# A change to a kernel

A Trainium2 kernel in raw Bass. Each change is traced through the code before it is run; then its result is given, and at the end why.

## The inputs

From the reference program:

~~~python
kernel_name = 'mk_gnn_resnorm_d2_gnn_r8_bd3a6d'
~~~

The reference program's inputs, by name, type and shape:

~~~text
x: float32 [12500, 32]
src: int32 [400000]
dst: int32 [400000]
edge_attr_2: float32 [400000, 2]
edge_attr_3: float32 [400000, 3]
edge_weight: float32 [400000]
L0_gnn_weight: float32 [9, 32, 32]
L0_gnn_root_w: float32 [32, 32]
L0_gnn_root_b: float32 [32]
L1_gnn_w1: float32 [1, 64]
L1_gnn_b1: float32 [64]
L1_gnn_w2: float32 [64, 384]
L1_gnn_b2: float32 [384]
~~~

## The kernel

This version passes the check below. Parts that the changes do not touch are left out, as marked.

~~~python
from contextlib import ExitStack
import concourse.bass as bass
from concourse import mybir
ALU = mybir.AluOpType
ACT = mybir.ActivationFunctionType
F32 = mybir.dt.float32
I32 = mybir.dt.int32
AX_X = mybir.AxisListType.X
P = 128
N = 12500
E = 400000
C = 32
T = E // P
G = 5
U = 5
B = T // (G * U)
TPP = 25
PL = T // TPP
WINDOW = 64
NP, NJ = 125, 100
TW = 6
HID = 64
R = 384
MUL = 8
ROW = 96
EPS = 1e-5
SLOTS = 3
CREDIT = U
SLOT = [u % SLOTS for u in range(U)]
AGO = [u - max(w for w in range(u - U, u) if SLOT[w % U] == SLOT[u]) for u in range(U)]
def back(g, u, k):
    return (g, u - k) if u >= k else (g - 1, u - k + U)
def place(g, u):
    return (g, u) if u < U else (g + 1, u - U)
def done(g, u):
# ... lines 36 to 41 stand in the diff
def build_program(nc, x, src, dst, edge_attr_2, edge_attr_3, edge_weight, weight0, root_w, root_b,
                  w1, b1, w2, b2, out):
    spans_dram = nc.dram_tensor("spans_dram", (PL, TW), F32).ap()
    table_dram = nc.dram_tensor("table_dram", (N, ROW), F32).ap()
    with ExitStack() as whole:
        def sbuf(name, shape, dtype=F32, scope=whole):
            return scope.enter_context(nc.sbuf_tensor(name, shape, dtype))
        keep = {
            "acc": sbuf("acc", [P, 12800]),
            "rel_t": sbuf("rel_t", [P, T]),
            "rho_t": sbuf("rho_t", [P, T, 3]),
            "nodes": sbuf("nodes", [P, NJ * C]),
# ... lines 54 to 67 left out
def unit_edges(array, i, u0, n):
    part = array[bass.ds(i * (U * EDGES) + u0 * EDGES, n * EDGES)]
    return part.rearrange("(u p j) -> p u j", u=n, j=G)
def unit_vectors(array, i, n):
    part = array[bass.ds(i * (U * EDGES), U * EDGES)]
    return part.rearrange("(u p j) c -> p u (j c)", u=U, j=G)
def load_passes(eng, keep):
    return eng.value_load(keep["span_i"][0:1, 0:1], min_val=0, max_val=N - 1) // WINDOW + 1
def start_passes(dve, keep, step, steps):
    dve.tensor_scalar(keep["window"][:, :], keep["iota"][:, :], -float(WINDOW), None, ALU.add)
    dve.tensor_scalar(keep["base_now"][:, :], keep["base_f"][0:1, :], -float(WINDOW), None, ALU.add).then_inc(step, 1)
    dve.wait_ge(step, steps + 1)
    return steps + 1
def next_pass(dve, keep, step, before):
    dve.tensor_scalar(keep["window"][:, :], keep["window"][:, :], float(WINDOW), None, ALU.add)
    dve.tensor_scalar(keep["base_now"][:, :], keep["base_now"][:, :], float(WINDOW), None, ALU.add).then_inc(step, 1)
# ... lines 84 to 87 left out
def load_offsets(nc, keep, first, n=U):
    row = keep["base_i"][0:1, bass.ds(first, n)]
    _, values = nc.values_load_multi_w_load_instructions(row, engines=(mybir.EngineType.DVE,), min_val=0, max_val=N,
                                                         skip_runtime_bounds_check_because="first destinations are node numbers, and clamped to N")
    return values
def load_indices(sp, src, idx, idx_landed, half, i):
    u0, n = ((0, 3), (3, 2))[half]
    sp.dma_start(idx[half][:, :, :], unit_edges(src, i, u0, n)).then_inc(idx_landed[half], 16)
def gather_unit(pool, table, idx, rows, width, u, gathers_begun, rows_landed):
    pool.sem_inc(gathers_begun, 1)
# ... lines 98 to 107 left out
def variance(dve, square, var, link):
    link(dve.tensor_reduce(var, square, AX_X, ALU.add))
    return dve.tensor_scalar(var, var, 1.0 / C, EPS, ALU.mult, ALU.add)
def scale(dve, part, var, approx, half, link):
    link(dve.reciprocal(approx, approx))
    link(dve.tensor_tensor(half, approx, var, ALU.mult))
    link(dve.scalar_tensor_tensor(out=half, in0=half, scalar=-0.5, in1=approx, op0=ALU.mult, op1=ALU.mult))
    link(dve.scalar_tensor_tensor(out=var, in0=half, scalar=1.5, in1=approx, op0=ALU.add, op1=ALU.mult))
    return dve.tensor_tensor(part, part, var.unsqueeze(2).to_broadcast(list(part.shape)), ALU.mult)
def spline_layer(nc, keep, x, src, dst, edge_attr_2, edge_attr_3, weight0, root_w, root_b, spans_dram, table_dram):
    acc, rel_t, rho_t, nodes, ident, base_f, idx = (keep[k] for k in ("acc", "rel_t", "rho_t", "nodes", "ident", "base_f", "idx"))
    K = 9 * C
# ... lines 120 to 125 stand in the diff
            return ctx.enter_context(nc.sbuf_tensor(name, shape, dtype))
        def psum(name, shape):
            return ctx.enter_context(nc.psum_tensor(name, shape, F32))
        def ring(name, shape, dtype=F32, n=SLOTS):
            return [sbuf(f"{name}{k}", shape, dtype) for k in range(n)]
# ... lines 131 to 148 stand in the diff
        bias, ones = sbuf("bias", [1, 4, C]), sbuf("ones", [1, NP])
        mid_r, mid_b, mid_w = sbuf("mid_r", [P, 4]), sbuf("mid_b", [1, 1]), sbuf("mid_w", [CH, 3])
        turned = ring("turned", [P, Q * C], n=2)
        turned_x = [turned[n][:, 0:4 * NP] for n in range(2)]
        count = ring("count", [NP, 2, Q // 2], n=2)
# ... lines 154 to 168 stand in the diff
        rw_turned, rw_ready, x_turned, x_copied = sem("rw_turned"), sem("rw_ready"), sem("x_turned"), sem("x_copied")
        root_ready, root_used = sem("root_ready"), sem("root_used")
        wk_landed, wk_ready = sem("wk_landed"), sem("wk_ready")
        idx_landed = [sem("l0_idx_a_landed"), sem("l0_idx_b_landed")]
        gathers_begun, window_ready, stream_landed, drained = sem("l0_gathers_begun"), sem("l0_window_ready"), sem("stream_landed"), sem("drained")
        rows_landed = [sem(f"l0_rows_landed{n}") for n in range(U)]
        basis_ready, spread_ready, hot_ready, near_ready = sem("basis_ready"), sem("spread_ready"), sem("l0_hot_ready"), sem("near_ready")
        summed, sums_ready, msg_ready, added = sem("summed"), sem("sums_ready"), sem("l0_msg_ready"), sem("l0_added")
        flat_ready, folded, folds_begun = sem("flat_ready"), sem("folded"), sem("folds_begun")
# ... lines 178 to 184 left out
        def _(sp):
# ... lines 186 to 189 left out
            for lo, hi in ROWSPLIT:
                sp.dma_start(dst_i[lo:hi, :], by_batch[lo:hi, :]).then_inc(dst_landed, 16)
# ... lines 192 to 195 left out
            for lo, hi in ROWSPLIT:
                sp.dma_start(nodes[lo:hi, :], by_node[lo:hi, :]).then_inc(nodes_landed, 16)
            for c in range(3):
                sp.dma_start(wk[0:CH, c, 0:C], weight0[3 * c:3 * c + 3].rearrange("k i o -> (k i) o")).then_inc(wk_landed, 16)
            def load_streams(i):
                sp.dma_start(dst_s[:, :, :], unit_edges(dst, i, 0, U)).then_inc(stream_landed, 16)
                sp.dma_start(pos_s[:, :, :], unit_vectors(edge_attr_2, i, 2)).then_inc(stream_landed, 16)
                sp.dma_start(vec_s[:, :, :], unit_vectors(edge_attr_3, i, 3)).then_inc(stream_landed, 16)
            load_streams(0)
# ... lines 205 to 210 left out
            with sp.Fori(0, passes) as p:
                def body(i, after):
                    g = p * B + i
                    for h, (u0, u1) in enumerate(((0, 3), (3, U))):
# ... lines 215 to 220 stand in the diff
            for h in range(2):
                sp.wait_ge(idx_landed[h], passes * (B * 16) + 16)
            sp.wait_ge(stream_landed, passes * (B * 48) + 48)
            sp.sem_inc(drained, 1)
            by_node = table_dram.rearrange("(p j) w -> p (j w)", p=NP)
            for n, (q0, q) in enumerate(PARTS):
                cols = slice(q0 * ROW, (q0 + q) * ROW)
                sp.wait_ge(table_ready, n + 1)
                for lo, hi in ROWSPLIT:
                    sp.dma_start(by_node[lo:hi, cols], table[lo:hi, cols]).then_inc(table_stored, 16)
            sp.wait_ge(table_stored, 32 * CHUNKS)
        @block.gpsimd
        def _(pool):
            pool.memset(ident[:, :], 0.0).then_inc(ident_made, 1)
# ... lines 235 to 245 left out
            with pool.Fori(0, passes * B - 1) as g:
                for u in range(U):
                    pool.wait_ge(spread_ready, done(g, u))
# ... lines 249 to 252 left out
        def _(dve):
            steps = [0]
            def link(ins):
                steps[0] += 1
                ins.then_inc(step, 1)
                dve.wait_ge(step, steps[0])
            dve.memset(rws[:, :], 0.0)
            link(dve.memset(wk[:, :, :], 0.0))
# ... lines 261 to 268 stand in the diff
            blocks = rw[:, :].rearrange("p (q c) -> p q c", c=C)
            link(dve.tensor_tensor(rw[:, :], x_ps[0][:, 0:P], ident[:, :], ALU.add))
            link(dve.tensor_reduce(mid_r[:, :], blocks, AX_X, ALU.add))
            link(dve.tensor_scalar(mid_r[:, :], mid_r[:, :], 1.0 / C, None, ALU.mult))
            dve.tensor_tensor(blocks, blocks, mid_r[:, :].unsqueeze(2).to_broadcast([P, 4, C]), ALU.subtract).then_inc(rw_ready, 1)
            dve.wait_ge(bias_landed, 16)
            link(dve.tensor_reduce(mid_b[:, :], bias[:, 0, :], AX_X, ALU.add))
            link(dve.tensor_scalar(mid_b[:, :], mid_b[:, :], 1.0 / C, None, ALU.mult))
            dve.tensor_tensor(bias[:, :, :], bias[:, :, :], mid_b[:, :].unsqueeze(2).to_broadcast([1, 4, C]), ALU.subtract).then_inc(rw_ready, 1)
            dve.wait_ge(dst_landed, 32)
            by_unit = dst_i.rearrange("p (u e) -> p u e", e=EDGES)
            dve.tensor_reduce(spans[:, 0:U], by_unit, AX_X, ALU.min)
            link(dve.tensor_reduce(span5[:, :], by_unit, AX_X, ALU.max))
# ... lines 282 to 288 stand in the diff
            dve.tensor_tensor(wk[0:CH, :, 0:C], wk[0:CH, :, 0:C], mid_w[:, :].unsqueeze(2).to_broadcast([CH, 3, C]), ALU.subtract).then_inc(wk_ready, 1)
            dve.wait_ge(base_landed, 16)
            first = base_f[:, :].rearrange("e (b w) -> e b w", w=TW)
            link(dve.tensor_reduce(widest[:, :], first[0:1, :, U], AX_X, ALU.max))
# ... lines 293 to 296 left out
            def prepare(g, i):
                def chain(ins, k):
                    ins.then_inc(prep, 1)
                    dve.wait_ge(prep, g * STEPS + k)
                tiles = bass.ds(i * UG, UG)
                rel = rel_t[:, tiles].rearrange("e (u j) -> e u j", j=G)
                pos = pos_s[:, :, :].rearrange("e u (j c) -> e (u j) c", c=2)
                vec = vec_s[:, :, :].rearrange("e u (j c) -> e (u j) c", c=3)
                f = factors[:, :, :].rearrange("e t (c k) -> e t c k", k=3)
                dve.wait_ge(stream_landed, g * 48 + 48)
                dve.tensor_copy(rel, dst_s[:, :, :])
# ... lines 308 to 313 stand in the diff
                chain(dve.tensor_scalar(f[:, :, :, 2], pos, 0.0, None, ALU.max), 3)
                chain(dve.tensor_tensor(f[:, :, :, 1], f[:, :, :, 0], f[:, :, :, 2], ALU.add), 4)
                chain(dve.tensor_scalar(f[:, :, :, 1], f[:, :, :, 1], -1.0, 1.0, ALU.mult, ALU.add), 5)
            def directions(g, i):
# ... lines 318 to 324 stand in the diff
                chain(dve.tensor_tensor(fix[:, :], near[:, :], near[:, :], ALU.mult), 7)
                chain(dve.tensor_tensor(fix[:, :], fix[:, :], length[:, :], ALU.mult), 8)
                chain(dve.tensor_scalar(fix[:, :], fix[:, :], -0.5, 1.5, ALU.mult, ALU.add), 9)
                chain(dve.tensor_tensor(fix[:, :], near[:, :], fix[:, :], ALU.mult), 10)
# ... lines 329 to 337 stand in the diff
                dve.tensor_tensor(hot[s][:, :, :], window_ps.unsqueeze(1).to_broadcast([P, G, WINDOW]),
                                  rel_t[:, bass.ds(i * UG + u * G, G)].unsqueeze(2).to_broadcast([P, G, WINDOW]), ALU.is_equal
                                  ).then_inc(hot_ready, 1)
                dve.wait_ge(basis_ready, done(g, u))
                dve.wait_ge(rows_landed[u], g * (16 * G) + 16 * G)
                dve.tensor_tensor(spread[s][:, :, 0:K].rearrange("e t (k c) -> e t k c", c=C),
                                  basis[s].unsqueeze(3).to_broadcast([P, G, 9, C]),
                                  rows[u][:, :, :].unsqueeze(2).to_broadcast([P, G, 9, C]), ALU.mult).then_inc(spread_ready, 1)
            def add(g, u, offset):
                dve.wait_ge(msg_ready, g + 2)
                dve.wait_ge(added, g * U + (u + CREDIT))
                at = acc[0:C + 1, bass.ds(offset, WINDOW)]
                dve.tensor_tensor(at, at, msg_ps[0:C + 1, u * WINDOW:(u + 1) * WINDOW], ALU.add).then_inc(added, 1)
            dve.sem_inc(summed, CREDIT)
            dve.sem_inc(msg_ready, 1)
            dve.sem_inc(added, CREDIT)
            LAG = 2
            with dve.Fori(0, passes) as p:
                next_pass(dve, keep, step, p * 2 + steps[0])
                dve.tensor_copy(window_ps, keep["window"][:, :]).then_inc(window_ready, 1)
                dve.wait_ge(window_ready, p + 1)
# ... lines 359 to 389 stand in the diff
                ins.then_inc(normal_step, 1)
                dve.wait_ge(normal_step, linked[0])
            for n in range(CHUNKS + 2):
                if n < CHUNKS:
                    b, q = n % 2, PARTS[n][1]
                    agg = agg_ps[b][0:NP, 0:2, 0:(q // 2) * (C + 1)].rearrange("p h (q c) -> p h q c", c=C + 1)
# ... lines 396 to 399 left out
                    dve.tensor_tensor(own.rearrange("p (h q) c -> p h q c", h=2), agg[:, :, :, 0:C],
                                      some.unsqueeze(3).to_broadcast([NP, 2, q // 2, C]), ALU.mult).then_inc(agg_used, 1)
                    dve.wait_ge(agg_used, n + 1)
                    dve.tensor_tensor(part_of(nodes, n), part_of(nodes, n), own, ALU.add).then_inc(centred, 1)
# ... lines 404 to 414 left out
        def _(pe):
            pe.wait_ge(ident_made, 2)
            pe.wait_ge(rw_landed, 64)
            pe.transpose(x_ps[0][:, 0:P], rws[:, :], ident[:, :]).then_inc(rw_turned, 1)
            pe.wait_ge(nodes_landed, 32)
            pe.wait_ge(rw_ready, 3)
            for m in range(len(GROUPS) + 1):
                if m < len(GROUPS):
# ... lines 423 to 425 left out
                    for k in range(steps):
                        last = pe.transpose(x_ps[m % 2][:, k * NP:(k + 1) * NP], nodes[0:NP, (j0 + 4 * k) * C:(j0 + 4 * k + 4) * C], ident[0:NP, 0:NP])
                    last.then_inc(x_turned, 1)
                if m >= 1:
# ... lines 430 to 433 left out
                    pe.matmul(root_ps[n % 2][0:NP, 0:steps * P].rearrange("p (k w) -> p k w", w=P), ones[:, :],
                              bias[:, :, :].rearrange("o q c -> o (q c)").unsqueeze(1).to_broadcast([1, steps, P]), start=True, stop=False,
                              skip_group_check=True)
                    for k in range(steps):
                        last = pe.matmul(root_ps[n % 2][0:NP, k * P:(k + 1) * P], turned_x[n % 2][:, k * NP:(k + 1) * NP], rw[:, :],
# ... lines 439 to 482 stand in the diff
                    body(i, False, False)
                body(B - 1, False, True)
            pe.wait_ge(added, passes * (B * U) + CREDIT)
            pe.sem_inc(adds_done, 1)
            for n, (q0, qn) in enumerate(PARTS):
                if n >= 2:
                    pe.wait_ge(agg_used, n - 1)
                for q in range(qn):
                    h, at = q // (qn // 2), (q % (qn // 2)) * (C + 1)
                    j = q0 + q
                    last = pe.transpose(agg_ps[n % 2][0:NP, h, at:at + C + 1], acc[0:C + 1, j:j + NJ * (NP - 1) + 1:NJ],
                                        ident[0:C + 1, 0:C + 1])
                last.then_inc(agg_turned, 1)
        @block.scalar
        def _(act):
            act.wait_ge(ident_made, 2)
            act.activation(acc[0:C + 1, HALF:], ident[0:C + 1, 64:65].to_broadcast([C + 1, 12800 - HALF]), ACT.Copy).then_inc(acc_zeroed, 1)
            for m in range(len(GROUPS) + 1):
                if m < len(GROUPS):
                    w = GROUPS[m][1] * NP
# ... lines 503 to 505 left out
                    act.activation(turned_x[m % 2][:, 0:w], x_ps[m % 2][:, 0:w], ACT.Copy).then_inc(x_copied, 1)
                if m >= 1:
                    j0, steps = GROUPS[m - 1]
# ... lines 509 to 551 stand in the diff
                    act.activation(sq[n % 2][:, 0:PARTS[n][1], :], part_of(nodes, n), ACT.Square).then_inc(squared, 1)
                if 1 <= n <= CHUNKS:
                    b, q = (n - 1) % 2, PARTS[n - 1][1]
                    act.wait_ge(var_ready, n)
                    act.activation(rootv[b][:, 0:q], var[b][:, 0:q], ACT.Sqrt).then_inc(root_taken, 1)
                if n >= 2:
                    q0, q = PARTS[n - 2]
                    here = table[:, q0 * ROW:(q0 + q) * ROW].rearrange("p (q k w) -> p q k w", k=6, w=16)
                    part = part_of(nodes, n - 2)
                    act.wait_ge(normal, n - 1)
                    act.activation(here[:, :, 0, 0:MUL], part[:, :, 0:MUL], ACT.Copy)
                    by_place = part[:, :, MUL:].rearrange("p q (v o) -> p q o v", o=3)
                    act.activation(here[:, :, 1:4, 0:MUL], by_place, ACT.Copy)
                    act.activation(here[:, :, 4:6, 0:MUL], by_place[:, :, 0:2, :], ACT.Copy).then_inc(table_ready, 1)
            act.wait_ge(agg_turned, CHUNKS)
            act.activation(acc[0:48, 0:HALF], ident[0:48, 64:65].to_broadcast([48, HALF]), ACT.Copy)
def tensor_edges(nc, keep, src, table_dram, edge_weight, w1, b1, w2, b2):
    acc, rel_t, rho_t, ident, idx = keep["acc"], keep["rel_t"], keep["rho_t"], keep["ident"], keep["idx"]
# ... lines 570 to 572 left out
    OUTS = 16 + 3 * MUL
    I17 = 17
    HALF = 16 * I17
    X, Y = 3, G - 3
    with ExitStack() as ctx:
        def sbuf(name, shape, dtype=F32):
            return ctx.enter_context(nc.sbuf_tensor(name, shape, dtype))
        def ring(name, shape, dtype=F32):
            return [sbuf(f"{name}{n}", shape, dtype) for n in range(SLOTS)]
        def psum(name, shape):
            return ctx.enter_context(nc.psum_tensor(name, shape, F32))
# ... lines 584 to 587 left out
        DIST = ((0, 3), (3, U))
        dist = [dist_ab[HID * h:HID * (h + 1), (u - DIST[h][0]) * G * P:(u - DIST[h][0] + 1) * G * P] for u, h in enumerate((0, 0, 0, 1, 1))]
        hidden = ring("hidden", [P, G * P])
        hot = ring("hot1", [P, G, WINDOW])
# ... lines 592 to 601 left out
        sums_ps = [psum(f"sums1_ps{n}", [P, 512]) for n in range(SLOTS)]
        TURN = 320
# ... lines 604 to 614 left out
        along_ready, full_ready, summed, red_ready = sem("along_ready"), sem("full_ready"), sem("l1_summed"), sem("red_ready")
        turned, added = sem("l1_turned"), sem("l1_added")
        block = ctx.enter_context(nc.Block())
        def load_dist(eng, i, h):
            u0, u1 = DIST[h]
# ... lines 620 to 624 left out
        def _(sp):
            for h in range(2):
                sp.sem_inc(idx_landed[h], 16)
# ... lines 628 to 635 left out
            with sp.Fori(0, passes) as p:
                def body(i, after):
                    g = p * B + i
                    for h, (u0, u1) in enumerate(DIST):
                        for u in range(u0, u1):
                            sp.wait_ge(rows_landed[u], (g + 1) * (16 * G))
                        load_indices(sp, src, idx, idx_landed, h, after)
# ... lines 643 to 647 left out
            sp.sem_inc(indices_done, 1)
        @block.gpsimd
        def _(pool):
            pool.sem_inc(prods_ready[1], CREDIT)
            passes = load_passes(pool, keep)
            with pool.Fori(0, passes) as p:
                with pool.Fori(0, B) as i:
                    g = p * B + i
                    for u in range(U):
                        pool.wait_ge(prods_ready[1], g * U + (u - U + 1 + CREDIT))
# ... lines 658 to 661 left out
        def _(act):
            act.activation(acc[0:48, 6400:], ident[0:48, 64:65].to_broadcast([48, 6400]), ACT.Copy).then_inc(acc_clear, 1)
            act.wait_ge(w_landed, 96)
            act.sem_inc(hidden_ready, CREDIT)
            passes = load_passes(act, keep)
            with act.Fori(0, passes) as p:
                act.wait_ge(window_ready, p + 2)
                def body(i, after):
                    g = p * B + i
                    for u in range(U):
                        s = SLOT[u]
                        tiles = bass.ds(i * (U * G) + u * G, G)
                        act.wait_ge(full_ready, freed(g, u))
                        act.activation(rho5[s][:, :, 0:3], rho_t[:, tiles, :], ACT.Copy)
                        act.activation(rho5[s][:, :, 3:5], rho_t[:, tiles, 0:2], ACT.Copy).then_inc(rho_ready, 1)
                        h = 0 if u < DIST[0][1] else 1
                        act.wait_ge(dist_landed[h], (g + 1) * 16)
                        act.wait_ge(radial_ready[1], freed(g, u))
                        act.activation(hidden[s][0:HID, :].rearrange("h (j p) -> h j p", p=P), dist[u].rearrange("h (p j) -> h j p", j=G), ACT.Relu, bias=b1c[HID * h:HID * (h + 1), 0:1],
                                       scale=w1c[HID * h:HID * (h + 1), 0:1]
                                       ).then_inc(hidden_ready, 1)
                        act.wait_ge(summed, freed(g, u))
                        for j in range(G):
                            last = act.activation(hot[s][:, j, :], keep["window"][:, :], ACT.Abs,
                                                  bias=rel_t[:, bass.ds(i * (U * G) + (u * G + j), 1)], scale=-1.0)
                        last.then_inc(apart_ready, 1)
                        act.wait_ge(apart_ready, done(g, u))
                        act.activation(hot[s][:, :, :], hot[s][:, :, :], ACT.Relu, bias=one[:, 0:1], scale=-1.0).then_inc(hot_ready, 1)
                        if u + 1 in (DIST[0][1], DIST[1][1]):
                            act.wait_ge(hidden_ready, done(g, u) + CREDIT)
                            load_dist(act, after, h)
# ... lines 693 to 697 left out
            act.sem_inc(dists_done, 1)
        @block.tensor
        def _(pe):
            pe.wait_ge(w_ready, 1)
            for h in range(2):
                pe.sem_inc(radial_ready[h], CREDIT)
            passes = load_passes(pe, keep)
            def radials(g, u):
                s = SLOT[u]
                pe.wait_ge(hidden_ready, done(g, u) + CREDIT)
                for h, (j0, tiles) in enumerate(((0, X), (X, Y))):
                    pe.wait_ge(prods_ready[h], g * U + (u + CREDIT))
# ... lines 710 to 712 left out
            def sum_edges(g, u):
                s = SLOT[u]
                pe.wait_ge(full_ready, done(g, u) + CREDIT)
                pe.wait_ge(hot_ready, done(g, u))
                pe.wait_ge(added, freed(g, u))
                for j in range(G):
                    for k in range(2):
                        last = pe.matmul(sums_ps[s][k * WINDOW:(k + 1) * WINDOW, 0:HALF], hot[s][:, j, :],
                                         prods[s][:, j, MUL + 16 * k:MUL + 16 * (k + 1), :].rearrange("e o i -> e (o i)"),
                                         start=(j == 0), stop=(j == G - 1))
                last.then_inc(summed, 1)
            def turn(g, u):
                s = SLOT[u]
                pe.wait_ge(red_ready, done(g, u))
                for k in range(2):
                    last = pe.matmul(sums_ps[s][k * 32:(k + 1) * 32, TURN:TURN + WINDOW], red[s][:, :], ident[:, k * WINDOW:(k + 1) * WINDOW],
                                     start=True, stop=True)
                last.then_inc(turned, 1)
            with pe.Fori(0, passes) as p:
                radials(p * B, 0)
                def body(i, first, last):
                    g = p * B + i
                    for u in range(U):
                        if u + 1 < U:
                            radials(g, u + 1)
                        elif not last:
                            radials(g + 1, 0)
                        sum_edges(g, u)
                        if u >= 1 or not first:
                            turn(*back(g, u, 1))
                    if last:
                        turn(g, U - 1)
# ... lines 745 to 749 left out
        def _(dve):
# ... lines 751 to 754 left out
            dve.wait_ge(w_zero, SLOTS + 1)
# ... lines 756 to 760 left out
            K = HID + 1
# ... lines 762 to 771 left out
            dve.wait_ge(w_zero, SLOTS + 2)
            dve.scalar_tensor_tensor(out=pb[:, :, 0:MUL], in0=r11[:, :, :, 0], scalar=k0, in1=pb[:, :, 0:MUL], op0=ALU.mult,
                                     op1=ALU.add).then_inc(w_ready, 1)
            dve.sem_inc(added, CREDIT)
            dve.sem_inc(prods_ready[0], CREDIT)
            dve.sem_inc(full_ready, CREDIT)
            dve.sem_inc(summed, CREDIT)
# ... lines 779 to 781 left out
            def inputs_a(g, i, u):
# ... lines 783 to 785 left out
                dve.wait_ge(rho_ready, done(g, u))
# ... lines 787 to 792 left out
            def inputs_b(g, u):
                s = SLOT[u]
                comp = rows[u][:, :, :].rearrange("e t (k w) -> e t k w", w=16)
                dve.wait_ge(dots_ready, done(g, u))
                dve.tensor_reduce(comp[:, :, 0, MUL:16], dots[:, :, :, :].rearrange("e t o v -> e t v o"), AX_X, ALU.add)
                dve.wait_ge(turns_ready, done(g, u))
                dve.tensor_tensor(comp[:, :, 1:4, MUL:16], turn_a[:, :, :, :], turn_b[:, :, :, :], ALU.subtract).then_inc(inputs_ready, 1)
            def products(g, u, h, first_of=None):
                s = SLOT[u]
                j0, tiles = ((0, X), (X, Y))[h]
                if h == 0:
                    dve.wait_ge(inputs_ready, done(g, u))
                    dve.wait_ge(summed, freed(g, u))
                dve.wait_ge(radial_ready[h], done(g, u) + CREDIT)
# ... lines 807 to 810 left out
                for j in range(tiles):
                    rb = radial[h][:, j, RA:R].rearrange("e (u i) -> e u i", i=16).unsqueeze(2).to_broadcast([P, MUL, 3, 16])
                    last = dve.tensor_tensor(prods[s][:, j0 + j, 16:OUTS, 0:16].rearrange("e (u o) i -> e u o i", o=3), rb,
                                             comp[:, j, 1:4, :].unsqueeze(1).to_broadcast([P, MUL, 3, 16]), ALU.mult)
                last.then_inc(prods_ready[h], 1)
                return offset
            def reduce_along(g, u):
                for h in range(2):
                    dve.wait_ge(prods_ready[h], done(g, u) + CREDIT)
                dve.tensor_reduce(along[:, :, :], prods[SLOT[u]][:, :, 0:MUL, 0:16], AX_X, ALU.add).then_inc(along_ready, 1)
            def spread_along(g, u):
                s = SLOT[u]
                VEC3 = [P, G, MUL, 3]
                dve.wait_ge(along_ready, done(g, u))
# ... lines 825 to 827 left out
            def reduce_sums(g, u):
                s = SLOT[u]
                dve.wait_ge(summed, done(g, u) + CREDIT)
                dve.tensor_reduce(red[s][:, 0:16], sums_ps[s][:, 0:HALF].rearrange("w (o i) -> w o i", i=I17), AX_X, ALU.add
                                  ).then_inc(red_ready, 1)
            def add(g, u, offset):
                dve.wait_ge(turned, done(g, u))
                dve.wait_ge(added, g * U + (u + CREDIT))
                at = acc[0:48, bass.ds(offset, WINDOW)]
                dve.tensor_tensor(at, at, sums_ps[SLOT[u]][0:48, TURN:TURN + WINDOW], ALU.add).then_inc(added, 1)
            with dve.Fori(0, passes) as p:
                next_pass(dve, keep, step, p * 2 + steps)
                dve.sem_inc(window_ready, 1)
                inputs_a(p * B, 0, 0)
                inputs_b(p * B, 0)
                def body(i, first, last):
                    g = p * B + i
                    for u in range(U):
                        if not last or u + 1 < U:
                            gn, un = place(g, u + 1)
                            i_n = place(i, u + 1)[0]
                            ahead = True
                        else:
                            ahead = False
                        offset = products(g, u, 0, i * U + (u - 2) if u >= 2 or not first else None)
                        if ahead:
                            inputs_a(gn, i_n, un)
                        products(g, u, 1)
                        if ahead:
                            inputs_b(gn, un)
                        reduce_along(g, u)
                        if u >= 1 or not first:
                            reduce_sums(*back(g, u, 1))
                        spread_along(g, u)
                        if u >= 2 or not first:
                            add(*back(g, u, 2), offset)
                    if last:
                        ends = load_offsets(nc, keep, B * U - 2, 2)
                        reduce_sums(g, U - 1)
                        add(g, U - 2, ends[0])
                        add(g, U - 1, ends[1])
# ... lines 869 to 873 left out
def tensor_nodes(nc, keep, out):
    acc, nodes, ident = keep["acc"], keep["nodes"], keep["ident"]
    W = 48
    with ExitStack() as ctx:
        def ring(name, shape):
            return [ctx.enter_context(nc.sbuf_tensor(f"{name}{k}", shape, F32)) for k in range(2)]
        def sem(name):
            return ctx.enter_context(nc.semaphore(name))
        agg_ps = [ctx.enter_context(nc.psum_tensor(f"agg1_ps{n}", [P, 2, 512], F32)) for n in range(2)]
# ... lines 883 to 889 left out
        def _(pe):
            for n, (q0, qn) in enumerate(PARTS):
                if n >= 2:
                    pe.wait_ge(taken, n - 1)
                for q in range(qn):
                    h, at = q // (qn // 2), (q % (qn // 2)) * W
                    j = q0 + q
                    last = pe.transpose(agg_ps[n % 2][0:NP, h, at:at + W], acc[0:W, j:j + NJ * (NP - 1) + 1:NJ], ident[0:W, 0:W])
                last.then_inc(turned, 1)
        @block.vector
        def _(dve):
            steps = [0]
            def link(ins):
                steps[0] += 1
                ins.then_inc(step, 1)
                dve.wait_ge(step, steps[0])
            for n in range(CHUNKS + 2):
                if n < CHUNKS:
# ... lines 908 to 911 left out
                    for h in range(2):
                        agg = agg_ps[b][0:NP, h, 0:half * W].rearrange("p (q k c) -> p q k c", k=3, c=16)[:, :, 0:3:2, :]
                        part = part_of(nodes, n)[:, h * half:(h + 1) * half, :].rearrange("p q (k c) -> p q k c", c=16)
                        last = dve.tensor_tensor(part, part, agg, ALU.add)
                    last.then_inc(taken, 1)
# ... lines 917 to 921 left out
                if 1 <= n <= CHUNKS:
# ... lines 923 to 926 left out
                    variance(dve, sq[b][:, 0:q, :], var[b][:, 0:q], link).then_inc(var_ready, 1)
                if n >= 2:
                    b, q = n % 2, PARTS[n - 2][1]
                    dve.wait_ge(root_taken, n - 1)
                    scale(dve, part_of(nodes, n - 2), var[b][:, 0:q], rootv[b][:, 0:q], mean[b][:, 0:q], link).then_inc(result, 1)
        @block.scalar
        def _(act):
# ... lines 934 to 942 left out
        def _(sp):
            by_node = out.rearrange("(p j) c -> p (j c)", p=NP)
            for n, (q0, q) in enumerate(PARTS):
                cols = slice(q0 * C, (q0 + q) * C)
                sp.wait_ge(result, n + 1)
                for lo, hi in ROWSPLIT:
                    sp.dma_start(by_node[lo:hi, cols], nodes[lo:hi, cols]).then_inc(stored, 16)
# ... lines 950 to 967 left out
~~~

## The check

Each version is built for the chip and then run in the instruction-level simulator with its race detector on. The run must end, and the outputs must be finite and agree with the reference within bounds. A version can fail by a data race, a semaphore race, a deadlock, NaN or inf, wrong values, a read of memory that it has not written, or a refusal by the build. The simulator fills memory that was never written with NaN and refuses most reads of bytes that still belong to an earlier tile.

## Change 1, to the kernel above

~~~diff
--- before.py
+++ after.py
@@ -36,6 +36,8 @@
     return g * U + (u + 1)
 def freed(g, u):
     return g * U + (u - AGO[u] + 1 + CREDIT)
+def last_round(g, u):
+    return g * U + (u - U + 1 + CREDIT)
 def filled(g, u, each):
     same = [w for w in range(U) if SLOT[w] == SLOT[u]]
     return g * (len(same) * each) + (same.index(u) + 1) * each
@@ -120,6 +122,12 @@
     CH = K // 3
     UG = U * G
     STEPS = 11
+    DEEP = U
+    ADD_LAG = 2
+    FOLDS = ((0, 2), (2, 2), (4, 1))
+    FOLD_OF = (0, 0, 1, 1, 2)
+    FOLD_AT, COLLECT_AT = (None, 1, 2, None, 0), (0, None, 1, 2, None)
+    KF = len(FOLDS)
     HALF = 6400
     with ExitStack() as ctx:
         def sbuf(name, shape, dtype=F32):
@@ -131,18 +139,22 @@
         def sem(name):
             return ctx.enter_context(nc.semaphore(name))
         rows = ring("rows", [P, G, C], n=U)
-        spread = ring("spread", [P, G, K + 1])
-        hot = ring("hot", [P, G, WINDOW])
-        flat = ring("flat", [WINDOW, K + 1])
+        shared = sbuf("shared", [P, NJ * ROW])
+        table = shared[0:NP, :]
+        A, H = G * (K + 1), G * WINDOW
+        spread = [shared[:, n * A:(n + 1) * A].rearrange("e (t k) -> e t k", k=K + 1) for n in range(DEEP)]
+        hot = [shared[:, DEEP * A + n * H:DEEP * A + (n + 1) * H].rearrange("e (t w) -> e t w", w=WINDOW) for n in range(DEEP)]
+        flat = ring("flat", [WINDOW, K + 1], n=DEEP)
+        HALVES = [((n % 2) * WINDOW, (n % 2 + 1) * WINDOW) for n in range(DEEP)]
         sums = sbuf("sums", [CH + 1, 3, U * WINDOW])
         wk = sbuf("wk", [CH + 1, 3, C + 1])
         dst_s = sbuf("dst_s", [P, U, G], I32)
         pos_s = sbuf("pos_s", [P, U, G * 2])
         vec_s = sbuf("vec_s", [P, U, G * 3])
+        vec_kept = sbuf("vec_kept", [P, UG, 3])
         factors = sbuf("factors", [P, UG, 6])
         square = sbuf("square", [P, UG, 3])
         length, near, fix = sbuf("length", [P, UG]), sbuf("near", [P, UG]), sbuf("fix", [P, UG])
-        table = sbuf("table", [NP, NJ * ROW])
         dst_i = table[0:PL, 0:TPP * P].bitcast(I32)
         span5, spans, widest = sbuf("span5", [PL, U]), sbuf("spans", [PL, TW]), sbuf("widest", [1, 1])
         rw, rws = sbuf("rw", [P, P]), sbuf("rws", [P, P])
@@ -154,15 +166,16 @@
         mean_e = ring("mean_e", [NP, Q, C], n=2)
         sq = [turned[n][0:NP, :].rearrange("p (q c) -> p q c", c=C) for n in range(2)]
         mean, var, rootv = ring("mean", [NP, Q], n=2), ring("var", [NP, Q], n=2), ring("rootv", [NP, Q], n=2)
-        sums_all = psum("sums_all", [P, SLOTS, 512])
-        sums_ps = [sums_all[:, n, :] for n in range(SLOTS)]
+        sums_all = psum("sums_all", [P, 3, 512])
+        sums_ps = [sums_all[lo:hi, n // 2, :] for n, (lo, hi) in enumerate(HALVES)]
         pair = psum("pair", [P, 2, 512])
         msg_ps, own_ps, side_ps = psum("msg_ps", [P, 512]), psum("own_ps", [P, 512]), psum("side_ps", [P, 512])
         x_ps, root_ps = [pair[:, n, :] for n in range(2)], [msg_ps, side_ps]
-        fold_ps = [bank[:, 0:3 * WINDOW].rearrange("k (c w) -> k c w", c=3) for bank in (pair[:, 0, :], pair[:, 1, :], side_ps)]
+        fold_ps = [bank[:, 0:3 * n * WINDOW].rearrange("k (c w) -> k c w", c=3)
+                   for bank, (_, n) in zip((pair[:, 0, :], pair[:, 1, :], side_ps), FOLDS)]
         agg_ps = [pair, sums_all]
         window_ps = own_ps[:, 0:WINDOW]
-        basis = [own_ps[:, WINDOW + n * 9 * G:WINDOW + (n + 1) * 9 * G].rearrange("e (t k) -> e t k", k=9) for n in range(SLOTS)]
+        basis = [own_ps[:, WINDOW + n * 9 * G:WINDOW + (n + 1) * 9 * G].rearrange("e (t k) -> e t k", k=9) for n in range(DEEP)]
         dst_landed, nodes_landed, rw_landed, bias_landed = sem("dst_landed"), sem("nodes_landed"), sem("rw_landed"), sem("bias_landed")
         ident_made, zeroed, spans_ready, spans_stored = sem("ident_made"), sem("zeroed"), sem("spans_ready"), sem("spans_stored")
         base_landed, span_ready, step, prep = sem("base_landed"), sem("span_ready"), sem("l0_step"), sem("prep")
@@ -215,6 +228,8 @@
                         for u in range(u0, u1):
                             sp.wait_ge(rows_landed[u], g * (16 * G) + 16 * G)
                         load_indices(sp, src, idx, idx_landed, h, after)
+                    sp.wait_ge(prep, g * STEPS + 3)
+                    load_streams(after)
                 with sp.Fori(0, B - 1) as i:
                     body(i, i + 1)
                 body(B - 1, 0)
@@ -261,8 +276,6 @@
             dve.memset(wk[CH:CH + 1, 2, C:C + 1], 1.0).then_inc(wk_ready, 1)
             dve.sem_inc(zeroed, 1)
             dve.memset(ones[:, :], 1.0).then_inc(rw_ready, 1)
-            for n in range(SLOTS):
-                dve.memset(spread[n][:, :, K:K + 1], 1.0)
             dve.memset(acc[0:C + 1, 0:HALF], 0.0).then_inc(acc_zeroed, 1)
             dve.wait_ge(rw_turned, 1)
             dve.wait_ge(ident_made, 3)
@@ -282,7 +295,9 @@
             link(dve.tensor_tensor(span5[:, :], span5[:, :], spans[:, 0:U], ALU.subtract))
             dve.tensor_reduce(spans[:, U:U + 1], span5[:, :], AX_X, ALU.max).then_inc(spans_ready, 1)
             dve.wait_ge(spans_ready, 1)
-            dve.memset(table[:, :], 0.0)
+            link(dve.memset(shared[:, :], 0.0))
+            for n in range(DEEP):
+                dve.memset(spread[n][:, :, K:K + 1], 1.0)
             dve.wait_ge(wk_landed, 48)
             link(dve.tensor_reduce(mid_w[:, :], wk[0:CH, :, 0:C], AX_X, ALU.add))
             link(dve.tensor_scalar(mid_w[:, :], mid_w[:, :], 1.0 / C, None, ALU.mult))
@@ -308,6 +323,7 @@
                 dve.tensor_tensor(square[:, :, :], vec, vec, ALU.mult)
                 chain(dve.tensor_scalar(pos, pos, 0.0, 1.0, ALU.max, ALU.min), 1)
                 dve.tensor_tensor(rel, rel, base_f[:, bass.ds(i * TW, U)].unsqueeze(2).to_broadcast([P, U, G]), ALU.subtract)
+                dve.tensor_copy(vec_kept[:, :, :], vec)
                 dve.tensor_reduce(length[:, :], square[:, :, :], AX_X, ALU.add)
                 chain(dve.tensor_scalar(pos, pos, 2.0, -1.0, ALU.mult, ALU.add), 2)
                 dve.tensor_scalar(f[:, :, :, 0], pos, -1.0, 0.0, ALU.mult, ALU.max)
@@ -318,7 +334,7 @@
                 def chain(ins, k):
                     ins.then_inc(prep, 1)
                     dve.wait_ge(prep, g * STEPS + k)
-                vec = vec_s[:, :, :].rearrange("e u (j c) -> e (u j) c", c=3)
+                vec = vec_kept[:, :, :]
                 rho = rho_t[:, bass.ds(i * UG, UG), :]
                 dve.wait_ge(near_ready, g + 1)
                 chain(dve.reciprocal(near[:, :], near[:, :]), 6)
@@ -329,9 +345,9 @@
                 dve.tensor_tensor(rho[:, :, 0:2], vec[:, :, 1:3], fix[:, :].unsqueeze(2).to_broadcast([P, UG, 2]), ALU.mult)
                 dve.tensor_tensor(rho[:, :, 2], vec[:, :, 0], fix[:, :], ALU.mult).then_inc(prep, 1)
             def build(g, i, u):
-                s = SLOT[u]
+                s = u
                 f = factors[:, u * G:(u + 1) * G, :]
-                dve.wait_ge(summed, freed(g, u))
+                dve.wait_ge(summed, last_round(g, u))
                 dve.tensor_tensor(basis[s].rearrange("e t (a b) -> e t a b", b=3),
                                   f[:, :, 0:3].unsqueeze(3).to_broadcast([P, G, 3, 3]),
                                   f[:, :, 3:6].unsqueeze(2).to_broadcast([P, G, 3, 3]), ALU.mult).then_inc(basis_ready, 1)
@@ -359,31 +375,32 @@
                 prepare(p * B, 0)
                 for u in range(LAG):
                     build(p * B, 0, u)
-                directions(p * B, 0)
-                def body(i, first, last):
+                def body(i, adds, last):
                     g = p * B + i
-                    if not first:
-                        offsets = load_offsets(nc, keep, (i - 1) * U)
+                    if adds:
+                        offsets = load_offsets(nc, keep, (i - ADD_LAG) * U)
                     for u in range(U):
+                        if u + LAG == U:
+                            directions(g, i)
+                            if not last:
+                                prepare(g + 1, i + 1)
                         if u + LAG < U:
                             build(g, i, u + LAG)
                         elif not last:
-                            if u + LAG == U:
-                                prepare(g + 1, i + 1)
                             build(g + 1, i + 1, u + LAG - U)
-                            if u + LAG == U:
-                                directions(g + 1, i + 1)
-                        if not first:
-                            for w in ((), (0,), (1,), (2,), (3, 4))[u]:
-                                add(g - 1, w, offsets[w])
-                body(0, True, False)
+                        if adds:
+                            for w in ((), (), (0,), (1, 2), (3, 4))[u]:
+                                add(g - ADD_LAG, w, offsets[w])
+                for i in range(ADD_LAG):
+                    body(i, False, False)
                 dve.wait_ge(acc_zeroed, 2)
-                with dve.Fori(1, B - 1) as i:
-                    body(i, False, False)
-                body(B - 1, False, True)
-                ends = load_offsets(nc, keep, (B - 1) * U)
-                for u in range(U):
-                    add(p * B + (B - 1), u, ends[u])
+                with dve.Fori(ADD_LAG, B - 1) as i:
+                    body(i, True, False)
+                body(B - 1, True, True)
+                for i in range(B - ADD_LAG, B):
+                    ends = load_offsets(nc, keep, i * U)
+                    for u in range(U):
+                        add(p * B + i, u, ends[u])
             linked = [0]
             def link_n(ins):
                 linked[0] += 1
@@ -439,44 +456,49 @@
                                          start=False, stop=True, skip_group_check=True)
                     last.then_inc(root_ready, 1)
             pe.wait_ge(wk_ready, 2)
-            pe.sem_inc(folded, CREDIT)
+            pe.sem_inc(folded, KF)
             pe.wait_ge(span_ready, 1)
             passes = load_passes(pe, keep)
             def sum_edges(g, u):
-                s = SLOT[u]
+                s = u
                 pe.wait_ge(hot_ready, done(g, u))
                 pe.wait_ge(spread_ready, done(g, u))
-                pe.wait_ge(flat_ready, freed(g, u))
+                pe.wait_ge(flat_ready, last_round(g, u))
                 for j in range(G):
-                    last = pe.matmul(sums_ps[s][0:WINDOW, 0:K + 1], hot[s][:, j, :], spread[s][:, j, :], start=(j == 0), stop=(j == G - 1))
+                    last = pe.matmul(sums_ps[s][:, 0:K + 1], hot[s][:, j, :], spread[s][:, j, :], start=(j == 0), stop=(j == G - 1))
                 last.then_inc(summed, 1)
-            def fold(g, u):
-                pe.wait_ge(flat_ready, done(g, u) + CREDIT)
-                pe.wait_ge(sums_ready, freed(g, u))
+            def fold(g, k):
+                u0, n = FOLDS[k]
+                pe.wait_ge(flat_ready, done(g, u0 + n - 1) + CREDIT)
+                pe.wait_ge(sums_ready, g * KF + (k + 1))
                 pe.sem_inc(folds_begun, 1)
-                for c in range(3):
-                    last = pe.transpose(fold_ps[SLOT[u]][0:CH + 1, c, :], flat[SLOT[u]][:, c * CH:c * CH + CH + 1], ident[0:WINDOW, 0:WINDOW])
+                for w in range(n):
+                    for c in range(3):
+                        last = pe.transpose(fold_ps[k][0:CH + 1, c, w * WINDOW:(w + 1) * WINDOW], flat[u0 + w][:, c * CH:c * CH + CH + 1],
+                                            ident[0:WINDOW, 0:WINDOW])
                 last.then_inc(folded, 1)
             def weigh(g):
-                pe.wait_ge(sums_ready, done(g, U - 1) + CREDIT)
+                pe.wait_ge(sums_ready, g * KF + KF + KF)
                 pe.wait_ge(added, g * U + CREDIT)
                 for c in range(3):
                     m = CH + (c == 2)
                     last = pe.matmul(msg_ps[0:C + 1, 0:U * WINDOW], wk[0:m, c, :], sums[0:m, c, :], start=(c == 0), stop=(c == 2))
                 last.then_inc(msg_ready, 1)
             with pe.Fori(0, passes) as p:
-                sum_edges(p * B, 0)
                 def body(i, first, last):
                     g = p * B + i
-                    for u in range(1, U):
+                    for u in range(U):
                         sum_edges(g, u)
-                        if u == 1 and not first:
+                        if u == U - 1 and not first:
                             weigh(g - 1)
-                        fold(g, u - 1)
-                    if not last:
-                        sum_edges(g + 1, 0)
-                    fold(g, U - 1)
+                        k = FOLD_AT[u]
+                        if k == 0:
+                            fold(g, 0)
+                        elif k is not None and not first:
+                            fold(g - 1, k)
                     if last:
+                        for k in range(1, KF):
+                            fold(g, k)
                         weigh(g)
                 body(0, True, False)
                 with pe.Fori(1, B - 1) as i:
@@ -509,43 +531,37 @@
                     act.wait_ge(root_ready, m)
                     act.activation(nodes[0:NP, j0 * C:j0 * C + steps * P], root_ps[(m - 1) % 2][0:NP, 0:steps * P], ACT.Copy).then_inc(root_used, 1)
             act.sem_inc(flat_ready, CREDIT)
-            act.sem_inc(sums_ready, CREDIT)
+            act.sem_inc(sums_ready, KF)
             act.wait_ge(span_ready, 1)
             passes = load_passes(act, keep)
-            def load_streams(g, after):
-                act.wait_ge(prep, g * STEPS + STEPS)
-                act.dma_start(dst_s[:, :, :], unit_edges(dst, after, 0, U)).then_inc(stream_landed, 16)
-                act.dma_start(pos_s[:, :, :], unit_vectors(edge_attr_2, after, 2)).then_inc(stream_landed, 16)
-                act.dma_start(vec_s[:, :, :], unit_vectors(edge_attr_3, after, 3)).then_inc(stream_landed, 16)
             def lengths(g):
                 act.wait_ge(prep, g * STEPS + 2)
                 act.activation(near[:, :], length[:, :], ACT.Sqrt).then_inc(near_ready, 1)
             with act.Fori(0, passes) as p:
-                lengths(p * B)
                 def flatten(g, u):
                     act.wait_ge(summed, done(g, u) + CREDIT)
-                    act.wait_ge(folded, freed(g, u))
-                    act.activation(flat[SLOT[u]][:, :], sums_ps[SLOT[u]][0:WINDOW, 0:K + 1], ACT.Copy).then_inc(flat_ready, 1)
-                def collect(g, u):
-                    act.wait_ge(folded, done(g, u) + CREDIT)
+                    act.wait_ge(folded, g * KF + (FOLD_OF[u] + 1))
+                    act.activation(flat[u][:, :], sums_ps[u][:, 0:K + 1], ACT.Copy).then_inc(flat_ready, 1)
+                def collect(g, k):
+                    u0, n = FOLDS[k]
+                    act.wait_ge(folded, g * KF + (k + 1 + KF))
                     act.wait_ge(msg_ready, g + 1)
-                    act.activation(sums[:, :, u * WINDOW:(u + 1) * WINDOW], fold_ps[SLOT[u]][0:CH + 1, :, :], ACT.Copy).then_inc(sums_ready, 1)
-                flatten(p * B, 0)
-                def body(i, last):
+                    act.activation(sums[:, :, u0 * WINDOW:(u0 + n) * WINDOW], fold_ps[k][0:CH + 1, :, :], ACT.Copy).then_inc(sums_ready, 1)
+                def body(i, first, last):
                     g = p * B + i
-                    for u in range(1, U):
+                    lengths(g)
+                    for u in range(U):
                         flatten(g, u)
-                        collect(g, u - 1)
-                        if u == 1:
-                            load_streams(g, 0 if last else i + 1)
-                        if u == 3 and not last:
-                            lengths(g + 1)
-                    if not last:
-                        flatten(g + 1, 0)
-                    collect(g, U - 1)
-                with act.Fori(0, B - 1) as i:
-                    body(i, False)
-                body(B - 1, True)
+                        k = COLLECT_AT[u]
+                        if k is not None and not first:
+                            collect(g - 1, k)
+                    if last:
+                        for k in range(KF):
+                            collect(g, k)
+                body(0, True, False)
+                with act.Fori(1, B - 1) as i:
+                    body(i, False, False)
+                body(B - 1, False, True)
             for n in range(CHUNKS + 2):
                 if n < CHUNKS:
                     act.wait_ge(centred, n + 1)
~~~

### Trace

1. The hunks, in order.
- `last_round(g, u)` = 5g+u+1.
- Constants: `DEEP` 5, `ADD_LAG` 2, `KF` 3, fold tables.
- `shared` holds `table`, five `spread`, five `hot`; `flat` gets five slots; new `vec_kept`.
- `sums_ps`: five half banks; `fold_ps` widens; five `basis` slots.
- SP issues `load_streams(after)` behind `prep`.
- The `spread` ones move behind a linked memset of `shared`.
- `prepare` fills `vec_kept`; `directions` reads it.
- `build` uses slot u; the DVE loop is reordered, adds lag two batches.
- PE: `folded` credit 3, paired folds, `weigh` at u=4.
- ACT: `sums_ready` credit 3, `load_streams` removed, new order.

2. Space. K=288, CH=96, B=125. `spread` takes 5·1445=7225 columns, `hot` 1600: 8825 ≤ 9600. SBUF loses 21180 bytes of rings and gains 2312+300. PSUM keeps 3+2+3=8 banks; `fold_ps[0]` uses 384 columns, `basis` ends at 64+225=289. All fits.

3. Start of `shared`. `dst_i` is read by the reduces, and `dve.wait_ge(spans_ready, 1)` precedes the memset. `link(dve.memset(shared...))` orders the zeros before the ones at column K, and the two `mid_w` links follow before any `build`. The extra link raises `steps[0]`, which `next_pass` reads after tracing those lines.

4. End of `shared`. Can ACT write `table` while PE reads `spread`? ACT's last `flatten` waits `summed` ≥ done(g,4)+5, the last matmul group, and the Trainium skill ("TensorE: Matmul & The Clock Gate") states that matmuls end in program order. That wait precedes the table copies and `table_ready`. Columns 8:16 of the blocks that `spread` and `hot` cover now hold finite residue instead of zeros. `inputs_b` overwrites `comp[:, :, 0, MUL:16]` and `comp[:, :, 1:4, MUL:16]`, and the printed product reads `1:4` behind `inputs_ready`. The reads in `inputs_a` are left out.

5. Streams. SP waits `prep` ≥ 11g+3: 3, 685 at g=62, 1367 at g=124. `dst_s` is read before chain 1, `vec_s` last by the `vec_kept` copy before chain 2, `pos` last by chain 3 itself. The unsignalled `f[..., 0]` read of `pos` sits directly before chain 3 on the same engine, and the increment of chain 3, a later compute instruction, covers it. `stream_landed`: batch g+1 is issued only after DVE passed 48g+48, so no later DMA fills that count. The total stays 48·B·passes+48. The removed ACT wait at 11g+11 guarded `vec_s` for `directions`, which now reads `vec_kept`.

6. `prep` order. `prepare(0)` gives 1–5; at u=3 `directions(0)` gives 6–11, then `prepare(1)` 12–16. The last body runs `directions(124)` alone, to 1375. `vec_kept` is rewritten after chain 1 (11(g+1)+1), which includes the final `rho` increment. `length` is rewritten after `near_ready` ≥ g+1 and chain 8. `lengths(g+1)` writes `near` at 11(g+1)+2, past chain 10. The counts agree with `STEPS`.

7. Slot reuse. With credit 5, 5g+u+1 means 5(g−1)+u+1 real increments, which is unit (g−1,u). `build(0,4)` needs 5, the credit; `build(1,0)` needs 6, the sum of (0,0). That frees `hot[u]` and `spread[u]`, and through `spread_ready` also `basis[u]`. `sum_edges` waits the same way for `flatten(g−1,u)`.

8. Fold counts. PE issues fold (g,0) at u=4, (g,1) and (g,2) at u=1 and 2 of the next body, or at the end of the last body: always order 0,1,2. Collects run 0,1,2 at u=0,2,3. `fold(g,k)` waits `sums_ready` ≥ 3g+k+1, which is collect (g−1,k); fold (1,0) needs 4, collect (0,0). `flatten(1,2)` needs `folded` ≥ 5, fold (0,1), the reader of `flat[2]` and `flat[3]`. `collect(g,k)` needs 3g+k+4, its own fold, and `msg_ready` ≥ g+1, `weigh(g−1)`. `weigh(0)` needs 6, all three collects. Collect (g,1) writes `sums` columns 128:256 from units 2 and 3, matching `w * WINDOW`. `folds_begun` now rises by 3 per batch; no printed line waits on it.

9. Is there a cycle? `weigh(g−1)` in PE body g needs collect (g−1,2), which follows fold (g−1,2) and, on ACT, `flatten(g,3)`, whose sums (g,3) and fold (g−1,1) are, like fold (g−1,2), earlier on PE. It also needs `added` ≥ 5g, the adds of g−2, finished at DVE body g, u=4. On the way DVE needs `weigh(g−2)` from PE body g−1, sums (g,0) and (g,1), `lengths(g)`, and streams g+1. `lengths(g)` follows `flatten(g−1,4)` and needs `prepare(g)` from DVE body g−1. Streams g+1 need the rows of g, released by the spreads of g−1; the gather lines themselves are left out. At g=124 PE runs `weigh(123)`, three folds, `weigh(124)`; ACT's final collects need `msg_ready` ≥ 125, given by `weigh(123)`; DVE adds 122 in the body, then 123 and 124. Every arrow points backwards.

10. Adds. Bodies 0 and 1 add nothing, so `acc_zeroed` still precedes the first add. Offsets start at (2−2)·5=0 and end at 620. `add(g,w)` keeps the order that `added` ≥ 5g+w+5 expects, and `weigh(g+1)` overwrites `msg_ps` only at 5(g+1)+5. One more `load_offsets` is traced; on the register budget the Trainium skill does not say.

11. Shared banks. `sums_ps[0]` is bank 0, partitions 0–63; `sums_ps[1]` is bank 0, partitions 64–127; units 2 and 3 split bank 1 likewise. `flatten(g,0)` reads while PE writes unit 1, and no wait separates them. Is that a collision? The Trainium skill ("PSUM — Partial Sum Buffer") measures collisions per bank and 32-partition quadrant, with different quadrants of one bank running clean. The reader holds quadrants 0–1, the writer 2–3. `start=True` clears bits only in the quadrants written, and each group ends before the next starts. The output start 64 is a legal column position. The warned case, two row tiles in one bank, does not arise: all operands start at partition 0. ACT copies partitions 64–127 to `flat` 0–63, each operand with its own start; `own_ps` stays with DVE alone.

12. Weighing. No count disagrees, no cycle appears and every reused slot has its wait. The riskiest new access is ACT's read of `sums_ps[0]` beside PE's write of `sums_ps[1]`, closed by the quadrant split in `sums_all[lo:hi, n // 2, :]`; a coarser check by whole bank would report a data race. Smaller risks are the residue in the table's padding and the extra register load. The forecast is a pass.

Verdict before the run: it passes the check (chance of passing: 66 in 100).

### Result

The version passed the check. It also gave the right result on a Trainium2 chip.

## Why change 1 passed

A near version failed with a data race:

~~~text
PsumBankConflict: PSUM bank conflict (core 0): Activation READ(pair) and the earlier PE WRITE(pair) both use PSUM bank 3, partitions 0-31, and nothing orders them: the earlier instruction is PE instruction #97 and engine Activation is only synchronized with PE instructions through #86.
Prior Instruction I-1588 :  PE Matmult out=[dt.float32@pair_set+320:[[1024, 97], [1, 64]]] in=[dt.float32@ident_set:[[128, 64], [1, 64]], dt.float32@flat_all_set+481:[[867, 64], [1, 97]]] start_tensor_calc=True stop_tensor_calc=True is_transpose=True tile_size=(64, 128) tile_position=(0, 0)  update:S[folded]++1
[cut]
~~~

From that version to this one (the hunks that bear on the fault; 5 others are left out):

~~~diff
--- before.py
+++ after.py
@@ -124,5 +124,9 @@
     STEPS = 11
     DEEP = U
-    FOLD_LAG, COLLECT_LAG, ADD_LAG = 3, 4, 2
+    ADD_LAG = 2
+    FOLDS = ((0, 2), (2, 2), (4, 1))
+    FOLD_OF = (0, 0, 1, 1, 2)
+    FOLD_AT, COLLECT_AT = (None, 1, 2, None, 0), (0, None, 1, 2, None)
+    KF = len(FOLDS)
     HALF = 6400
     with ExitStack() as ctx:
@@ -169,5 +172,6 @@
         msg_ps, own_ps, side_ps = psum("msg_ps", [P, 512]), psum("own_ps", [P, 512]), psum("side_ps", [P, 512])
         x_ps, root_ps = [pair[:, n, :] for n in range(2)], [msg_ps, side_ps]
-        fold_ps = [bank[:, 0:3 * WINDOW].rearrange("k (c w) -> k c w", c=3) for bank in (pair[:, 0, :], pair[:, 1, :], pair[:, 0, 3 * WINDOW:], pair[:, 1, 3 * WINDOW:], side_ps)]
+        fold_ps = [bank[:, 0:3 * n * WINDOW].rearrange("k (c w) -> k c w", c=3)
+                   for bank, (_, n) in zip((pair[:, 0, :], pair[:, 1, :], side_ps), FOLDS)]
         agg_ps = [pair, sums_all]
         window_ps = own_ps[:, 0:WINDOW]
@@ -464,14 +468,16 @@
                     last = pe.matmul(sums_ps[s][:, 0:K + 1], hot[s][:, j, :], spread[s][:, j, :], start=(j == 0), stop=(j == G - 1))
                 last.then_inc(summed, 1)
-            def fold(g, u):
-                pe.wait_ge(flat_ready, done(g, u) + CREDIT)
-                pe.wait_ge(sums_ready, last_round(g, u))
+            def fold(g, k):
+                u0, n = FOLDS[k]
+                pe.wait_ge(flat_ready, done(g, u0 + n - 1) + CREDIT)
+                pe.wait_ge(sums_ready, g * KF + (k + 1))
                 pe.sem_inc(folds_begun, 1)
-                lo, hi = HALVES[u]
-                for c in range(3):
-                    last = pe.transpose(fold_ps[u][0:CH + 1, c, :], flat[u][:, c * CH:c * CH + CH + 1], ident[lo:hi, lo:hi])
+                for w in range(n):
+                    for c in range(3):
+                        last = pe.transpose(fold_ps[k][0:CH + 1, c, w * WINDOW:(w + 1) * WINDOW], flat[u0 + w][:, c * CH:c * CH + CH + 1],
+                                            ident[0:WINDOW, 0:WINDOW])
                 last.then_inc(folded, 1)
             def weigh(g):
-                pe.wait_ge(sums_ready, done(g, U - 1) + CREDIT)
+                pe.wait_ge(sums_ready, g * KF + KF + KF)
                 pe.wait_ge(added, g * U + CREDIT)
                 for c in range(3):
@@ -532,10 +541,11 @@
                 def flatten(g, u):
                     act.wait_ge(summed, done(g, u) + CREDIT)
-                    act.wait_ge(folded, last_round(g, u))
-                    act.activation(flat[u], sums_ps[u][:, 0:K + 1], ACT.Copy).then_inc(flat_ready, 1)
-                def collect(g, u):
-                    act.wait_ge(folded, done(g, u) + CREDIT)
+                    act.wait_ge(folded, g * KF + (FOLD_OF[u] + 1))
+                    act.activation(flat[u][:, :], sums_ps[u][:, 0:K + 1], ACT.Copy).then_inc(flat_ready, 1)
+                def collect(g, k):
+                    u0, n = FOLDS[k]
+                    act.wait_ge(folded, g * KF + (k + 1 + KF))
                     act.wait_ge(msg_ready, g + 1)
-                    act.activation(sums[:, :, u * WINDOW:(u + 1) * WINDOW], fold_ps[u][0:CH + 1, :, :], ACT.Copy).then_inc(sums_ready, 1)
+                    act.activation(sums[:, :, u0 * WINDOW:(u0 + n) * WINDOW], fold_ps[k][0:CH + 1, :, :], ACT.Copy).then_inc(sums_ready, 1)
                 def body(i, first, last):
                     g = p * B + i
~~~

The weakest place is the PSUM space for the folds: five units share three banks, and ACT reads one fold while PE writes another. The rule comes from the Trainium skill ("PSUM — Partial Sum Buffer"): two engines on one bank and 32-partition quadrant need a semaphore between them, even on disjoint columns. The message agrees.

Here `zip((pair[:, 0, :], pair[:, 1, :], side_ps), FOLDS)` gives each fold a whole bank. `collect` waits for `folded` ≥ `g * KF + (k + 1 + KF)`, which follows the last transpose into that bank. The next `fold` there waits for `sums_ready` ≥ `g * KF + (k + 1)`, the previous collect of that bank.

The near version split `pair[:, 0, :]` between units 0 and 2 by columns (`pair[:, 0, 3 * WINDOW:]`), and likewise units 1 and 3, all on partitions 0–96. In `fold` and `collect` its waits on `sums_ready` and `folded` asked only for the same unit's count. I-1588 writes at `pair_set+320`, which is 192+2·64, the last transpose of unit 2; its input offset 481 = 289+192 agrees. The message is cut before the ACT instruction. Only units 0 and 2 are collected from that bank, and the printed waits order `collect` of unit 2 against its own fold, which leaves `collect` of unit 0. In the original kernel each `fold_ps` slot also owned a bank.

The halves of `sums_ps` share banks too, but in different quadrants, and the check and the chip run accepted that.

The trace in hindsight. The forecast was right. Steps 8 and 11 decided it: step 8 tied each `fold` and `collect` to the same index k, and step 11 applied the quadrant rule to `sums_ps`. No step stated that each `fold_ps[k]` owns a whole bank, the fact that makes the waits of step 8 sufficient; step 12 ranked `sums_ps` as the riskiest access. Steps 4 and 9 rested on left-out lines (`inputs_a`, the gathers). Step 10 left the register budget open. The result settles these for this run: the table residue, the extra `load_offsets` and the fear of a whole-bank check caused no failure.

To carry over. When a change packs several PSUM slots into one bank, list the bank and quadrants of each slot. Slots that differ only in columns and are used by two engines need an order, here by waits, between every access of one engine and every access of the other to that bank, while slots in different quadrants do not.
